# A change to a kernel

A Trainium2 kernel in Tile. Each change is traced through the code before it is run; then its result is given, and at the end why.

## The kernel

This version passes the check below. Parts that the changes do not touch are left out, as marked.

~~~python
from contextlib import ExitStack, nullcontext
import concourse.bass as bass
import concourse.tile as tile
from concourse import mybir
from concourse._compat import with_exitstack
from concourse.masks import make_identity
FP = mybir.dt.float32
BF = mybir.dt.bfloat16
I32 = mybir.dt.int32
AF = mybir.ActivationFunctionType
ALU = mybir.AluOpType
AX = mybir.AxisListType
PSUM = bass.MemoryType.PSUM
DRAM = bass.MemoryType.DRAM
P = 128
EPS = 1e-5
HC = 32
GT = 4
SB = 2
# ... lines 20 to 22 left out
TERMS = 3
# ... lines 24 to 30 left out
class Piece:
    def __init__(self, name, start, row, used, cap, first, second):
        self.name, self.start, self.row, self.used, self.n = name, start, row, used, row * P
        self.cap, self.first, self.second = cap, first, second
@with_exitstack
def kernel_body(
# ... lines 37 to 49 left out
    rw1,
    rb1,
    rw2,
    rb2,
    ew1,
    eb1,
    ew2,
    eb2,
    ew3,
    eb3,
    out,
):
    nc = tc.nc
    N, D = x.shape
    E = src.shape[0]
    H = gw1.shape[1]
    NX = rw2.shape[1]
    FH = ew1.shape[2]
    CB = D // P
    assert D == 2 * P and H == P and FH == D and rw1.shape[1] == P
    W = D + 2
    NTILE = -(-N // P)
    NGRP = -(-NTILE // GT)
    NBLK = -(-NTILE // SB)
# ... lines 74 to 83 stand in the diff
        per = hot.n * min(BN, N - blk * BN) / N
        def bound(k, sign):
            at = min(1.0, E / hot.n * (P * k / N) ** 0.5) * per
            return at + sign * 5 * at**0.5
        lo = 0 if d == 0 else int(bound(d, -1) // P)
        hi = -int(-bound(d + 1, 1) // P)
        return max(0, lo), min(hot.cap, hi)
    def rows_of(t):
        return min(P, N - t * P)
    def node_groups():
        for g in range(NGRP):
            t0 = g * GT
            nt = min(GT, NTILE - t0)
            rows = min(GT * P, N - t0 * P)
            if rows % P:
                assert nt == 1, "the rows that don't fill a tile make a group of their own"
            yield g, t0, nt, rows, min(P, rows)
    const = ctx.enter_context(tc.tile_pool(name="const", bufs=1))
    dram = ctx.enter_context(tc.tile_pool(name="dram", bufs=1, space=DRAM))
    y_rows = dram.tile([N, TERMS * W], BF, name="y_rows")
    table = dram.tile([TROWS, W], FP, name="table")
    xnT_d = dram.tile([NTILE, P, CB, P], FP, name="xnT_d")
    lists = {p.name: dram.tile([p.n + p.cap * P], FP, name=f"list_{p.name}") for p in pieces}
    yh = const.tile([P, HB, TERMS, W], BF, name="yh")
    kv = const.tile([P, CB, P], FP, name="kv")
    dn = const.tile([P, NTILE, 2], FP, name="dn")
    nc.vector.memset(dn, 0.0)
    ident = const.tile([P, P], FP, name="ident")
    make_identity(nc, ident)
    eps_t = const.tile([P, 1], FP, name="eps_t")
    nc.vector.memset(eps_t, EPS)
    ones = const.tile([P, P], FP, name="ones")
    nc.vector.memset(ones, 1.0)
    count = const.tile([P, BN], BF, name="count")
    nc.gpsimd.iota(count, pattern=[[1, BN]], base=0, channel_multiplier=0, allow_small_or_imprecise_dtypes=True)
    thr = const.tile([P, NTHR], FP, name="thr")
    nc.gpsimd.iota(thr, pattern=[[-BN, NTHR]], base=-BN, channel_multiplier=0, allow_small_or_imprecise_dtypes=True)
    nc.vector.tensor_scalar(thr, thr, 0.5, None, op0=ALU.add)
    first_d = const.tile([P, HOT], FP, name="first_d")
    nc.gpsimd.iota(first_d, pattern=[[P, HOT]], base=0, channel_multiplier=0, allow_small_or_imprecise_dtypes=True)
    def column(ap, n, name):
        t = const.tile([P, n], FP, name=name)
        with nc.allow_non_contiguous_dma(reason="a vector over partitions"):
            nc.scalar.dma_start(t, ap.rearrange("(n p) -> p n", p=P))
        return t
    def spread(ap, n, name):
        t = const.tile([P, n], FP, name=name)
        nc.scalar.dma_start(t, bass.AP(tensor=ap.tensor, offset=ap.offset, ap=[[0, P], [1, n]]))
# ... lines 132 to 138 stand in the diff
    sp_large = srt.__enter__()
    row_i = sp_small.tile([P, 1], I32, name="row_i")
    nc.gpsimd.iota(row_i, pattern=[[0, 1]], base=0, channel_multiplier=1)
    even = sp_small.tile([P, 1], I32, name="even")
    nc.vector.tensor_scalar(even, row_i, 31, BASE, op0=ALU.logical_shift_left, op1=ALU.bitwise_xor)
    odd = sp_small.tile([P, 1], I32, name="odd")
    nc.vector.tensor_scalar(odd, even, SIGN, None, op0=ALU.bitwise_xor)
    def pool_of(p):
        return sp_large if p.row == 1024 else sp_small
    cnts = const.tile([P, len(pieces), NTHR], FP, name="cnts")
    raw = {}
    for p in pieces:
        ends = []
        for nm, ap in (("src", src), ("dst", dst)):
            t = pool_of(p).tile([P, p.row], I32, name=f"{nm}_{p.name}")
            if p.used < P:
                nc.vector.memset(t, (1 << LOW) - 1 if nm == "src" else 0)
            nc.sync.dma_start(
                t[: p.used], ap[p.start : p.start + p.used * p.row].rearrange("(p t) -> p t", p=p.used)
            )
            ends.append(t)
# ... lines 160 to 214 left out
    def turned(p, k, name, back):
        o = pool_of(p).tile([P, max(p.row, P)], FP, name=f"{name}_{p.name}", bufs=2)
        if p.row < P:
            ps = sq_ps.tile([P, 4 * P], FP, name="turn")
# ... lines 219 to 222 left out
        for c0 in range(0, p.row, 4 * P):
            ps = sq_ps.tile([P, 4 * P], FP, name="turn")
# ... lines 225 to 255 left out
    def sort(p, between=()):
        k = keys_of(p)
        yield 3.0 * p.row, 0
        k = yield from rows_sorted(p, k)
        for step_between in between:
            step_between()
        for m in range(1, 8):
            k = yield from merged(p, k, m)
        nc.sync.dma_start(lists[p.name][: p.n].rearrange("(p t) -> p t", p=P), k)
        nc.sync.dma_start(lists[p.name][p.n :].rearrange("(p t) -> p t", p=P), pad[:, : p.cap])
    def counts(i):
        p = pieces[i]
        junk = pool_of(p).tile([P, p.row], BF, name=f"junk_{p.name}")
        for b in range(NTHR):
            nc.scalar.activation(
                junk, raw[p.name][0], AF.Sign, bias=thr[:, b : b + 1], accum_out=cnts[:, i, b : b + 1]
            )
            yield 0, 60 + 1.1 * p.row
    starts = const.tile([P, len(pieces), NBLK], I32, name="starts")
    nc.vector.memset(starts, 0)
    def starts_of(i0, i1):
        n = i1 - i0
        ps = sq_ps.tile([P, 4 * P], FP, name="turn")
        pc = ps[:, : n * NTHR]
        nc.tensor.matmul(pc, ones, cnts[:, i0:i1], start=True, stop=True)
        for i in range(i0, i1):
            nc.vector.tensor_scalar(
                starts[:, i, 1:], pc[:, (i - i0) * NTHR : (i - i0 + 1) * NTHR], -0.5, 0.5 * pieces[i].n,
                op0=ALU.mult, op1=ALU.add,
            )
    xn_pool = tc.tile_pool(name="xn", bufs=1, side="right")
    xnp = xn_pool.__enter__()
    xn_all = xnp.tile([P, NTILE, D], FP, name="xn_all")
    gw1_t = const.tile([P, CB, H], FP, name="gw1_t")
    nc.scalar.dma_start(gw1_t, gw1.rearrange("(c p) h -> p c h", p=P))
    gb1_t = column(gb1, 1, "gb1_t")
    gw2_t = const.tile([P, 1], FP, name="gw2_t")
    nc.scalar.dma_start(gw2_t, gw2)
    gb2_t = spread(gb2, 1, "gb2_t")
    klw_t = column(klw.rearrange("h o c -> (h o c)"), CB, "klw_t")
    klb_t = column(klb.rearrange("h o c -> (h o c)"), CB, "klb_t")
    vlw_t = spread(vlw, D, "vlw_t")
    vlb_t = spread(vlb, D, "vlb_t")
    n_ps = tc.tile_pool(name="n_ps", bufs=1, space=PSUM)
    p_n = n_ps.__enter__()
    n_work = tc.tile_pool(name="n_work", bufs=1, side="right")
    nw = n_work.__enter__()
# ... lines 303 to 308 stand in the diff
        mv = nw.tile([P, NTILE, 2], FP, name="mv")
        nc.vector.memset(mv[:, NTILE - 1], 1.0)
        for t in range(NTILE):
            r = rows_of(t)
            st = nw.tile([P, 6], FP, name="st", bufs=2)
            nc.vector.bn_stats(st[:r], xn_all[:r, t])
            nc.vector.bn_aggr(mv[:r, t], st[:r])
            yield 500, 0
        nc.scalar.activation(rstd_n, mv[:, :, 1], AF.Sqrt, bias=eps_t)
        yield 0, 2500
# ... lines 319 to 324 stand in the diff
            for j in range(nt):
                nc.scalar.activation(
                    xg[:, j], xg[:, j], AF.Identity,
                    scale=rstd_n[:r, t0 + j : t0 + j + 1], bias=shift_n[:r, t0 + j : t0 + j + 1],
                )
            yield 0, 1600
            xnT = nw.tile([P, GT, CB, P], FP, name=f"xnT{line}")
            turns = [sq_ps.tile([P, GT * P], FP, name="turn") for _ in range(CB)]
            for c, pT in enumerate(turns):
                for j in range(nt):
                    nc.tensor.transpose(pT[:, j * P : j * P + r], xg[:, j, c * P : (c + 1) * P], ident[:r, :r])
            for c, pT in enumerate(turns):
                nc.scalar.copy(xnT[:, :nt, c, :r], pT[:, :rows].rearrange("p (t n) -> p t n", n=r))
            nc.sync.dma_start(
                xnT_d[t0 : t0 + nt, :, :, :r].rearrange("t p c n -> p t c n"), xnT[:, :nt, :, :r]
            )
            yield 0, 2500
            ph = p_n.tile([P, GT * P], FP, name=f"ph{line}")
            for c in range(CB):
# ... lines 344 to 350 stand in the diff
            for j in range(nt):
                nc.tensor.matmul(ph[:r, j : j + 1], hT[:, j * P : j * P + r], gw2_t, start=True, stop=True)
# ... lines 353 to 358 stand in the diff
                ys = nw.tile([P, GT, TERMS, W], BF, name=f"ys{line}")
            ysr = ys[:r, :nt]
            rest = nw.tile([P, GT, W], FP, name=f"rest{line}")
# ... lines 362 to 367 stand in the diff
            nc.vector.tensor_tensor(rest[:r, :nt, D], w[:r, :nt], ysr[:, :, 0, D], op=ALU.subtract)
            for j in range(nt):
                nc.vector.scalar_tensor_tensor(
                    rest[:r, j, :D], xg[:, j], w[:r, j : j + 1], ysr[:, j, 0, :D], op0=ALU.mult, op1=ALU.subtract
# ... lines 372 to 377 stand in the diff
                ysr.rearrange("p t k w -> p t (k w)"),
            )
            yield 1200, 0
    class Line:
        def __init__(self, steps, before=()):
            self.steps, self.before, self.due, self.open = steps, before, 0.0, True
    clock = [0.0]
    def run(lines, until=None):
        while True:
            ready = [a for a in lines if a.open and not any(b.open for b in a.before)]
            if not ready or (until is not None and clock[0] >= until):
                break
            due = [a for a in ready if a.due <= clock[0]]
            if not due:
                clock[0] = min(a.due for a in ready)
                continue
            a = due[0]
            try:
                busy, wait = next(a.steps)
                clock[0] += busy
                a.due = clock[0] + wait
            except StopIteration:
                a.open = False
        if until is not None:
# ... lines 402 to 422 stand in the diff
    hp1 = ctx.enter_context(tc.tile_pool(name="e_h", bufs=16))
    csp = ctx.enter_context(tc.tile_pool(name="e_c", bufs=HELD))
    def window_load(blk, ps, name):
        wt = wn.tile([sum(p.cap for p in ps), P], FP, name=f"wt_{name}")
        c0 = 0
        for p in ps:
            at = nc.sync.value_load(starts[0:1, pieces.index(p), blk : blk + 1], min_val=0, max_val=p.n)
            nc.sync.dma_start(
                wt[c0 : c0 + p.cap], lists[p.name][bass.ds(at, p.cap * P)].rearrange("(j q) -> j q", q=P)
# ... lines 432 to 434 left out
    def window_keys(wt, name):
        n = wt.shape[0]
        pT = p_t.tile([P, GT * P], FP, name="pT")
        nc.tensor.transpose(pT[:, :n], wt, ident[:n, :n])
        keys = wn.tile([P, n], I32, name=f"keys_{name}")
        nc.scalar.copy(keys.bitcast(FP), pT[:, :n])
        return keys, n
    def cold_window(wt):
        keys, n = window_keys(wt, "a")
        dsts = wn.tile([P, n], I32, name="dsts")
        nc.vector.tensor_scalar(dsts, keys, (1 << LOW) - 1, None, op0=ALU.bitwise_and)
        srcs = wn.tile([P, n], I32, name="srcs")
# ... lines 447 to 451 left out
    for blk in range(NBLK):
# ... lines 453 to 462 left out
    class Cold:
# ... lines 464 to 476 left out
        def make(self):
            blk, half, j, _, _ = steps_c[self.made]
# ... lines 479 to 481 left out
            if (blk, j) not in self.gts:
                gt = gp.tile([P, TERMS, W], BF, name="gt")
                nc.gpsimd.indirect_dma_start(
                    out=gt.rearrange("p k w -> p (k w)"),
                    out_offset=None,
                    in_=y_rows,
                    in_offset=bass.IndirectOffsetOnAxis(ap=dsts[:, j : j + 1], axis=0),
                )
                self.gts[blk, j] = gt
            hot1 = hp1.tile([P, P], BF, name="hot1")
            nc.vector.tensor_scalar(
                hot1, count[:, half * P : (half + 1) * P], loc[:, j : j + 1], None, op0=ALU.is_equal
# ... lines 494 to 496 left out
        def step(self):
            while self.made < min(len(steps_c), self.done + AHEAD):
                self.make()
            blk, half, j, start, stop = steps_c[self.done]
            if start:
                self.pu = p_u.tile([P, W], FP, name="pu")
            hot1, gt = self.hot.pop(self.done), self.gts[blk, j]
            for k in range(TERMS):
                nc.tensor.matmul(
                    self.pu, hot1, gt[:, k], start=(start and k == 0), stop=(stop and k == TERMS - 1)
                )
            if stop:
                cs = csp.tile([P, W], FP, name="cs")
                nc.scalar.copy(cs, self.pu)
# ... lines 511 to 516 stand in the diff
    h_work = tc.tile_pool(name="h_work", bufs=2, side="right")
# ... lines 518 to 564 stand in the diff
            s_row = p_t.tile([P, GT * P], FP, name="pT")
            nc.tensor.transpose(s_row[:, :P], gs[:, P : P + 1].to_broadcast([P, P]), ident)
            vw, vb = vlw_t[:, c * P : (c + 1) * P], vlb_t[:, c * P : (c + 1) * P]
            a = hw.tile([P, P], FP, name=f"kva{c}", bufs=1)
            nc.vector.tensor_tensor(a, gs[:, :P], vw, op=ALU.mult)
            nc.vector.scalar_tensor_tensor(a, vb, gs[:, P : P + 1], a, op0=ALU.mult, op1=ALU.add)
            nc.vector.tensor_scalar(a, a, klw_t[:, c : c + 1], None, op0=ALU.mult)
            b = hw.tile([P, P], FP, name=f"kvb{c}", bufs=1)
            nc.vector.tensor_tensor(b, s_row[:, :P], vw, op=ALU.mult)
            nc.vector.scalar_tensor_tensor(b, vb, float(N), b, op0=ALU.mult, op1=ALU.add)
            nc.vector.scalar_tensor_tensor(a, b, klb_t[:, c : c + 1], a, op0=ALU.mult, op1=ALU.add)
            nc.vector.scalar_tensor_tensor(a, a, 1.0 / N, one_head, op0=ALU.mult, op1=ALU.mult)
            nc.vector.tensor_tensor(kv[:, c, :], a, ident, op=ALU.add)
            yield 2000, 0
    def equal_keys():
        here = hw.tile([P, hot.row], FP, name="here", bufs=1)
# ... lines 581 to 587 stand in the diff
        nc.vector.tensor_tensor(here, here, there, op=ALU.is_equal)
        nc.vector.tensor_reduce(worst[:, 1:2], here, axis=AX.X, op=ALU.max)
# ... lines 590 to 600 stand in the diff
            cold_edges.step()
            clock[0] += 200.0
            due = max(due + 1300.0, clock[0])
            run(beside, due)
# ... lines 605 to 635 stand in the diff
    p_h = ctx.enter_context(tc.tile_pool(name="h_ps", bufs=2, space=PSUM))
    def bank():
        return p_x.tile([P, GT * P], FP, name="px")
    def bank_h():
        return p_h.tile([P, GT * P], FP, name="ph")
    F32NS, BFNS = 1.67, 112.0
    hot_wt = {}
    def hot_counts(blk):
        if not hot_wt:
            hot_wt[blk] = window_load(blk, [hot], "b")
        keys, n = window_keys(hot_wt.pop(blk), "b")
        if blk + 1 < NBLK:
            hot_wt[blk + 1] = window_load(blk + 1, [hot], "b")
        hi = op1.tile([P, n], I32, name="hi")
        nc.vector.tensor_scalar(hi, keys, 18, 31, op0=ALU.logical_shift_right, op1=ALU.bitwise_and)
        lo = op1.tile([P, n], I32, name="lo")
        nc.vector.tensor_scalar(lo, keys, BN - 1, None, op0=ALU.bitwise_and)
        loc = op1.tile([P, n], FP, name="hloc")
        nc.vector.tensor_scalar(loc, hi, float(-blk), float(BN), op0=ALU.add, op1=ALU.mult)
        nc.vector.tensor_tensor(loc, loc, lo, op=ALU.add)
        rd = op1.tile([P, n], I32, name="rd")
        nc.vector.tensor_scalar(rd, keys, 8, 1023, op0=ALU.logical_shift_right, op1=ALU.bitwise_and)
        rdl = op1.tile([P, HOT, n], FP, name="rdl")
        nc.vector.tensor_tensor(
            rdl,
            rd[:, None, :].to_broadcast([P, HOT, n]),
            first_d[:, :, None].to_broadcast([P, HOT, n]),
            op=ALU.subtract,
        )
        yield 0, 0
        cn = op1.tile([P, HOT, BN], BF, name="cn")
        todo = [(d, j) for d in range(HOT) for j in range(*hot_range(blk, d))]
        made, matrices = {}, []
        for i, (d, j) in enumerate(todo):
            while len(matrices) < min(len(todo), i + 6):
                d1, j1 = todo[len(matrices)]
                if j1 not in made:
                    made[j1] = ohp.tile([P, BN], BF, name="to")
                    nc.vector.tensor_scalar(made[j1], count, loc[:, j1 : j1 + 1], None, op0=ALU.is_equal)
                fr = ohp.tile([P, P], BF, name="fr")
                nc.vector.tensor_scalar(fr, count[:, :P], rdl[:, d1, j1 : j1 + 1], None, op0=ALU.is_equal)
                matrices.append(fr)
            if i == 0:
                yield 0, 3000.0
            j0, j1 = hot_range(blk, d)
            if j == j0:
                pa = bank_h()[:, :BN]
            nc.tensor.matmul(pa, matrices[i], made[j], start=(j == j0), stop=(j == j1 - 1))
            if j == j1 - 1:
                nc.scalar.copy(cn[:, d], pa)
# ... lines 686 to 694 stand in the diff
                for k in range(TERMS):
                    nc.tensor.matmul(
                        pu[:, :W],
                        cn[:, d, s * P : (s + 1) * P],
                        yh[:, d, k],
                        start=(d == 0 and k == 0),
                        stop=(d == HOT - 1 and k == TERMS - 1),
# ... lines 702 to 707 stand in the diff
        nc.vector.tensor_scalar(dn[:r, t, :], cs[:r, D:], 1e-12, None, op0=ALU.max)
# ... lines 709 to 720 stand in the diff
            for c in range(CB):
                nc.tensor.matmul(
                    pm[:r, c * P : (c + 1) * P], xT[:, j, c, :r], kv[:, c, :], start=True, stop=True
                )
            nc.vector.tensor_tensor(u[:r, j, :], pm[:r, :D], u[:r, j, :], op=ALU.add)
            yield 2 * P * F32NS, 2 * P * F32NS
    def before_experts(u, nt, rows, r, kept):
        mv = wk.tile([P, GT, 2], FP, name="mv")
# ... lines 729 to 733 left out
        rstd = wk.tile([P, GT], FP, name="rstd")
        nc.scalar.activation(rstd[:r, :nt], mv[:r, :nt, 1], AF.Sqrt, bias=eps_t[:r])
        nc.vector.reciprocal(rstd[:r, :nt], rstd[:r, :nt])
        f = wk.tile([P, GT, D], FP, name="f", bufs=1)
        for j in range(nt):
            nc.vector.tensor_scalar(
                f[:r, j, :], u[:r, j, :], mv[:r, j, 0:1], rstd[:r, j : j + 1], op0=ALU.subtract, op1=ALU.mult
# ... lines 741 to 743 left out
        fT = wk.tile([P, CB, GT * P], FP, name="fT")
        for c in range(CB):
            pT = bank()
# ... lines 747 to 750 left out
        ph = bank()
# ... lines 752 to 770 left out
        nc.vector.tensor_reduce(mx, lg, axis=AX.X, op=ALU.max)
# ... lines 772 to 775 left out
        nc.vector.tensor_reduce(se, pr, axis=AX.X, op=ALU.add)
# ... lines 777 to 808 left out
    def experts(u, nt, rows, r, kept, into, started=lambda: None):
        fT, gate = kept
        pT = bank()
# ... lines 812 to 819 left out
        for j0 in range(0, nt, 2):
# ... lines 821 to 827 left out
        def layer(name, w, bias, e, ins):
            h = hp.tile([P, CB, GT * P], FP, name=name)
            made[name, e] = h
            for f in range(CB):
                ph = bank()
# ... lines 833 to 842 left out
                nc.scalar.activation(h[:, f, :rows], ph[:, :rows], AF.Relu, bias=bc)
        def last(e):
            h2 = made.pop(("h2", e))
            for j0 in range(0, nt, 2):
                po, js = pair(j0)
                for j in js:
                    for c in range(CB):
                        nc.tensor.matmul(
                            po[:r, j - j0],
                            h2[:, c, j * P : j * P + r],
                            ew_t[2][:, e, c, :],
                            start=(c == 0),
                            stop=(c == CB - 1),
                        )
                    yield CB * D * F32NS
                for j in js:
                    nc.vector.scalar_tensor_tensor(
                        acc[:r, j, :], po[:r, j - j0], gate[:r, j, e : e + 1], acc[:r, j, :], op0=ALU.mult, op1=ALU.add
                    )
        made = {}
        for i in range(NX + 2):
            if i < NX:
                yield from layer("h1", ew_t[0], eb1_t, i, fT)
            if 1 <= i <= NX:
                yield from layer("h2", ew_t[1], eb2_t, i - 1, made.pop(("h1", i - 1)))
# ... lines 868 to 885 stand in the diff
                load(g)
        def to_sums(self):
            for g, (_, t0, nt, rows, r) in enumerate(groups):
                while g not in nodes:
                    yield None
                u, xT = nodes[g]
                yield from node_terms(u, xT, nt, r)
                self.terms = g
                self.next_load()
                for blk in range(t0 // SB, -(-(t0 + nt) // SB)):
                    while min(NTILE, (blk + 1) * SB) - 1 not in cold_edges.sums:
                        yield None
                    yield from hot_sums(blk, u)
                while self.ended < g - 2:
                    yield None
                kept[g] = []
                self.chain.append((g, before_experts(u, nt, rows, r, kept[g])))
        def to_experts(self):
            for g, (_, t0, nt, rows, r) in enumerate(groups):
# ... lines 905 to 934 left out
    ALL = 1.1 * NTILE / GT * (64 * GT * P * F32NS + 2 * (45 * BFNS + 2 * HOT * TERMS * BFNS) + GT * 2 * P * F32NS)
    SHARE = 0.8
    with tc.manual_schedule(engines=ORDERED):
        work = Work()
        credit = 0.0
        while cold_edges.done < len(steps_c):
            if len(cold_edges.sums) < HELD - 2:
                cold_edges.step()
                work.now += TERMS * BFNS
                credit += max(0.0, (work.left - LAST) / (len(steps_c) - cold_edges.done + 1))
            else:
                credit = max(credit, 1000.0)
            while credit > 0:
                took = work.step()
                if took is None:
                    credit = 0.0
                    break
                credit -= took
        while work.ended < last_group:
# ... lines 954 to 964 stand in the diff
    nc.tensor.matmul(total[:, 0:1], ones, found, start=True, stop=True)
    nc.vector.tensor_scalar(worst[:, 2:3], total[:, 0:1], float(E), None, op0=ALU.not_equal)
    any_here = wk.tile([P, 1], FP, name="any_here")
    nc.vector.tensor_reduce(any_here, worst, axis=AX.X, op=ALU.max)
    nc.tensor.matmul(total[:, 1:2], ones, any_here, start=True, stop=True)
    any_bad = wk.tile([P, 1], FP, name="any_bad")
    nc.vector.tensor_scalar(any_bad, total[:, 1:2], 1.0, None, op0=ALU.min)
    nc.vector.tensor_copy(bad, any_bad)
    def edges_again(e0, r):
        s_i = op1.tile([P, 1], I32, name="hi")
        d_i = op1.tile([P, 1], I32, name="lo")
        for t_sb, ends in ((s_i, src), (d_i, dst)):
            nc.sync.dma_start(t_sb[:r], ends[bass.ds(e0, r)].rearrange("(p t) -> p t", t=1))
        s_f = op1.tile([P, 1], FP, name="hloc")
        nc.vector.tensor_copy(s_f[:r], s_i[:r])
        same = bank()
        nc.tensor.transpose(same[:r, :r], s_f[:r].to_broadcast([r, r]), ident[:r, :r])
        eq = hp1.tile([P, P], BF, name="hot1")
        nc.vector.tensor_scalar(eq[:r, :r], same[:r, :r], s_f[:r], None, op0=ALU.is_equal)
        dup = wk.tile([P, GT * P], FP, name="rh", bufs=1)
        nc.vector.tensor_tensor(dup[:r, :r], eq[:r, :r], before[:r, :r], op=ALU.mult)
        cnt = op1.tile([P, 1], FP, name="rdl")
        nc.vector.tensor_reduce(cnt[:r], dup[:r, :r], axis=AX.X, op=ALU.max)
# ... lines 988 to 991 left out
        gt = gp.tile([P, TERMS, W], BF, name="gt")
        nc.gpsimd.indirect_dma_start(
            out=gt[:r].rearrange("p k w -> p (k w)"),
            out_offset=None,
            in_=y_rows,
            in_offset=bass.IndirectOffsetOnAxis(ap=d_i[:r], axis=0),
        )
        ps = bank()
        for k in range(TERMS):
            nc.tensor.matmul(ps[:r, :W], eq[:r, :r], gt[:r, k], start=(k == 0), stop=(k == TERMS - 1))
        sm = csp.tile([P, W], FP, name="cs")
        nc.scalar.copy(sm[:r], ps[:r, :W])
        nc.gpsimd.indirect_dma_start(
            out=table,
            out_offset=bass.IndirectOffsetOnAxis(ap=row[:r], axis=0),
            in_=sm[:r],
            in_offset=None,
            compute_op=ALU.add,
        )
    def nodes_again(t, r):
        u, xT = node_load(1, r, x[bass.ds(t * P, r)], xnT_d[bass.ds(t, 1)])
        for _ in node_terms(u, xT, 1, r):
            pass
        cs = csp.tile([P, W], FP, name="cs")
# ... lines 1016 to 1018 left out
        for _ in before_experts(u, 1, r, r, parts):
            pass
        for _ in experts(u, 1, r, r, parts, out[bass.ds(t * P, r)]):
            pass
    with tc.If(nc.values_load(bad[0:1, 0:1], min_val=0, max_val=1) > 0):
        zero = csp.tile([P, W], FP, name="cs")
# ... lines 1025 to 1058 left out
_OUTS = [((6250, 256), "float32")]
def kernel(**inputs):
# ... lines 1061 to 1067 left out
    for name in _INS:
        a = _np.ascontiguousarray(inputs[name])
        arrays[f"in_{name}_dram"] = a
        args.append(nc.dram_tensor(f"in_{name}_dram", a.shape, _mybir.dt.from_np(a.dtype), kind="ExternalInput").ap())
    for i, (shape, dtype) in enumerate(_OUTS):
        dt = _mybir.dt.from_np(_np.dtype(dtype))
        args.append(nc.dram_tensor(f"out_{i}_dram", shape, dt, kind="ExternalOutput").ap())
# ... lines 1075 to 1077 left out
    got = tuple(r.results[0][f"out_{i}_dram"] for i in range(len(_OUTS)))
    return got[0]
~~~

## The check

Each version is built for the chip and then run in the instruction-level simulator with its race detector on. The run must end, and the outputs must be finite and agree with the reference within bounds. A version can fail by a data race, a semaphore race, a deadlock, NaN or inf, wrong values, a read of memory that it has not written, or a refusal by the build. The simulator fills memory that was never written with NaN and refuses most reads of bytes that still belong to an earlier tile. Tile gives a tile its slot at its first write; tiles of one tag take their slots in the order in which the code first writes them, while other ready work may be reordered; a deadlock over slots is found when the kernel is built.

## Change 1, to the kernel above

~~~diff
--- before.py
+++ after.py
@@ -74,10 +74,11 @@
     TROWS = -(-(N + P) // P) * P
     BN = SB * P
     assert N < 1 << LOW
-    cold = [Piece("a", 65536, 1024, P, 44, 23, 19), Piece("c", 196608, 32, (E - 196608) // 32, 2, 2, 0)]
+    cold = [Piece("a", 65536, 1024, P, 44, 23, 19)]
     hot = Piece("b", 0, 512, P, 23, 23, 0)
     pieces = cold + [hot]
-    assert E == 196608 + cold[1].used * 32
+    FEW = 196608
+    NFEW = -(-(E - FEW) // P)
     HOT = 6
     NTHR = NBLK - 1
     def hot_range(blk, d):
@@ -132,7 +133,7 @@
         return t
     p_u = ctx.enter_context(tc.tile_pool(name="e_pu", bufs=2, space=PSUM))
     p_t = ctx.enter_context(tc.tile_pool(name="e_pt", bufs=1, space=PSUM))
-    sps = tc.tile_pool(name="s_ps", bufs=3, space=PSUM)
+    sps = tc.tile_pool(name="s_ps", bufs=2, space=PSUM)
     sq_ps = sps.__enter__()
     sp_small = ctx.enter_context(tc.tile_pool(name="srt", bufs=1))
     srt = tc.tile_pool(name="srt_a", bufs=1)
@@ -303,6 +304,29 @@
     groups = list(node_groups())
     for g, t0, nt, rows, r in groups:
         nc.sync.dma_start(xn_all[:r, t0 : t0 + nt], x[t0 * P : t0 * P + rows].rearrange("(t p) d -> p t d", p=r))
+    few = []
+    for nm, ap in (("src_c", src), ("dst_c", dst)):
+        t = nw.tile([P, NFEW], I32, name=nm)
+        whole = (E - FEW) // P
+        nc.sync.dma_start(t[:, :whole], ap[FEW : FEW + whole * P].rearrange("(p t) -> p t", t=whole))
+        if E > FEW + whole * P:
+            rest = E - FEW - whole * P
+            nc.sync.dma_start(t[:rest, whole:], ap[FEW + whole * P :].rearrange("(p t) -> p t", t=1))
+        few.append(t)
+    few_f = nw.tile([P, NFEW], FP, name="few_f")
+    few_eq = nw.tile([P, NFEW, P], BF, name="few_eq")
+    few_n = nw.tile([P, NFEW], FP, name="few_n")
+    few_row = nw.tile([P, NFEW], I32, name="few_row")
+    nc.vector.memset(few_n, 0.0)
+    before = const.tile([P, P], BF, name="before")
+    other = const.tile([P, 1], FP, name="other")
+    nc.gpsimd.iota(other, pattern=[[0, 1]], base=N, channel_multiplier=1, allow_small_or_imprecise_dtypes=True)
+    nc.gpsimd.iota(before, pattern=[[1, P]], base=0, channel_multiplier=-1, allow_small_or_imprecise_dtypes=True)
+    nc.vector.tensor_scalar(before, before, 0.0, None, op0=ALU.is_lt)
+    zero = nw.tile([P, W], FP, name="zero")
+    nc.vector.memset(zero, 0.0)
+    for t in range(TROWS // P):
+        nc.sync.dma_start(table[t * P : (t + 1) * P], zero)
     rstd_n = nw.tile([P, NTILE], FP, name="rstd_n")
     shift_n = nw.tile([P, NTILE], FP, name="shift_n")
     def deviations():
@@ -319,6 +343,76 @@
         nc.vector.reciprocal(rstd_n, rstd_n)
         nc.vector.scalar_tensor_tensor(shift_n, mv[:, :, 0], -1.0, rstd_n, op0=ALU.mult, op1=ALU.mult)
         yield 600, 500
+    hsq = const.tile([P, NTILE, D // HC], FP, name="hsq")
+    one_head = const.tile([P, P], FP, name="one_head")
+    centre = const.tile([P, P], FP, name="centre")
+    head_of = const.tile([P, P // HC], FP, name="head_of")
+    nc.vector.memset(hsq, 1.0)
+    nc.vector.memset(one_head, 0.0)
+    nc.vector.memset(head_of, 0.0)
+    for h in range(P // HC):
+        nc.vector.memset(one_head[h * HC : (h + 1) * HC, h * HC : (h + 1) * HC], 1.0)
+        nc.vector.memset(head_of[h * HC : (h + 1) * HC, h : h + 1], 1.0)
+    nc.vector.scalar_tensor_tensor(centre, one_head, -1.0 / HC, ident, op0=ALU.mult, op1=ALU.add)
+    HB4 = P // HC
+    dev_ps = [p_u.tile([P, GT * P], FP, name="pu") for _ in range(2)]
+    dv = p_n.tile([P, GT * P], FP, name="dv")
+    def few_equals():
+        nc.vector.tensor_copy(few_f, few[0])
+        for i0, k, r in [(i, min(4, whole - i), P) for i in range(0, whole, 4)] + [(i, 1, E - FEW - i * P) for i in range(whole, NFEW)]:
+            for j in range(k):
+                nc.tensor.transpose(
+                    dv[:r, j * P : j * P + r], few_f[:r, i0 + j : i0 + j + 1].to_broadcast([r, r]), ident[:r, :r]
+                )
+            yield 0, 3000
+            same = dv[:r, : k * P].rearrange("p (t n) -> p t n", n=P)[:, :, :r]
+            nc.vector.tensor_tensor(
+                few_eq[:r, i0 : i0 + k, :r], same, few_f[:r, i0 : i0 + k, None].to_broadcast([r, k, r]), op=ALU.is_equal
+            )
+            dup = nw.tile([P, 4, P], BF, name="dup")
+            nc.vector.tensor_tensor(
+                dup[:r, :k, :r], few_eq[:r, i0 : i0 + k, :r], before[:r, None, :r].to_broadcast([r, k, r]), op=ALU.mult
+            )
+            nc.vector.tensor_reduce(few_n[:r, i0 : i0 + k], dup[:r, :k, :r], axis=AX.X, op=ALU.max)
+            yield 2000, 0
+        few_alt = nw.tile([P, NFEW], FP, name="few_alt")
+        nc.vector.tensor_scalar(few_alt, few_f, -1.0, other, op0=ALU.mult, op1=ALU.add)
+        nc.vector.tensor_tensor(few_alt, few_alt, few_n, op=ALU.mult)
+        nc.vector.tensor_tensor(few_row, few_alt, few_f, op=ALU.add)
+        yield 300, 0
+    def few_edges():
+        got = {}
+        def gather(i):
+            if i < NFEW:
+                r = min(P, E - FEW - i * P)
+                gt = nw.tile([P, TERMS, W], BF, name="gt_c", bufs=3)
+                nc.gpsimd.indirect_dma_start(
+                    out=gt[:r].rearrange("p k w -> p (k w)"),
+                    out_offset=None,
+                    in_=y_rows,
+                    in_offset=bass.IndirectOffsetOnAxis(ap=few[1][:r, i : i + 1], axis=0),
+                )
+                got[i] = r, gt
+        gather(0)
+        gather(1)
+        for i in range(NFEW):
+            gather(i + 2)
+            yield 0, 4500
+            r, gt = got.pop(i)
+            ps = p_t.tile([P, GT * P], FP, name="pT")
+            for k in range(TERMS):
+                nc.tensor.matmul(
+                    ps[:r, :W], few_eq[:r, i, :r], gt[:r, k], start=(k == 0), stop=(k == TERMS - 1)
+                )
+            sm = nw.tile([P, W], FP, name="sm", bufs=3)
+            nc.scalar.copy(sm[:r], ps[:r, :W])
+            nc.gpsimd.indirect_dma_start(
+                out=table,
+                out_offset=bass.IndirectOffsetOnAxis(ap=few_row[:r, i : i + 1], axis=0),
+                in_=sm[:r],
+                in_offset=None,
+                compute_op=ALU.add,
+            )
     def node_rows(line):
         for g, t0, nt, rows, r in groups[line::2]:
             xg = xn_all[:r, t0 : t0 + nt]
@@ -344,7 +438,9 @@
                 nc.tensor.matmul(
                     ph[:, :rows], gw1_t[:, c, :], xnT[:, :nt, c, :r], start=(c == 0), stop=(c == CB - 1)
                 )
-            yield 0, 3000
+            yield 0, 2500
+            dev = dev_ps[line]
+            nc.tensor.matmul(dev[:, :rows], centre, xnT[:, :nt, 0, :r], start=True, stop=True)
             hT = nw.tile([P, GT * P], FP, name=f"hT{line}")
             nc.scalar.activation(hT[:, :rows], ph[:, :rows], AF.Relu, bias=gb1_t)
             ph = p_n.tile([P, GT * P], FP, name=f"ph{line}")
@@ -353,6 +449,9 @@
             yield 0, 1500
             w = nw.tile([P, GT], FP, name=f"w{line}")
             nc.scalar.activation(w[:r, :nt], ph[:r, :nt], AF.Sigmoid, bias=gb2_t[:r])
+            sq = nw.tile([P, CB, GT * P], FP, name=f"sq{line}")
+            nc.scalar.activation(sq[:, 0, :rows], dev[:, :rows], AF.Square)
+            nc.tensor.matmul(dev[:, :rows], centre, xnT[:, :nt, 1, :r], start=True, stop=True)
             if t0 + nt <= HB:
                 ys = yh[:, t0 : t0 + nt]
             else:
@@ -362,6 +461,13 @@
             for j in range(nt):
                 nc.scalar.activation(ysr[:, j, 0, :D], xg[:, j], AF.Copy, scale=w[:r, j : j + 1])
             yield 0, 2200
+            nc.scalar.activation(sq[:, 1, :rows], dev[:, :rows], AF.Square)
+            for j in range(nt):
+                for c in range(CB):
+                    nc.tensor.matmul(
+                        ph[:r, P + (j * CB + c) * HB4 : P + (j * CB + c + 1) * HB4],
+                        sq[:, c, j * P : j * P + r], head_of, start=True, stop=True,
+                    )
             nc.vector.memset(ys[:, :nt, 0, D + 1 :], 1.0)
             nc.vector.memset(rest[:, :nt, D + 1 :], 0.0)
             nc.vector.tensor_copy(ysr[:, :, 0, D], w[:r, :nt])
@@ -372,6 +478,9 @@
                 )
             nc.scalar.copy(ysr[:, :, 1], rest[:r, :nt])
             yield 2000, 1500
+            nc.vector.tensor_copy(
+                hsq[:r, t0 : t0 + nt].rearrange("p t h -> p (t h)"), ph[:r, P : P + nt * CB * HB4]
+            )
             nc.vector.tensor_tensor(ysr[:, :, 2], rest[:r, :nt], ysr[:, :, 1], op=ALU.subtract)
             nc.sync.dma_start(
                 y_rows[t0 * P : t0 * P + rows].rearrange("(t p) w -> p t w", p=r),
@@ -402,21 +511,22 @@
             clock[0] = max(clock[0], until)
     ORDERED = {getattr(mybir.EngineType, e) for e in ("PE", "DVE", "Activation", "Pool", "SP")}
     line_s = Line(counts(0))
-    line_t = Line(counts(1), before=[line_s])
+    line_t = Line(few_equals(), before=[line_s])
     line_d = Line(deviations())
-    lines_y = [Line(node_rows(i), before=[line_d, line_t]) for i in range(2)]
-    line_c = Line(sort(cold[1]))
-    line_a = Line(sort(cold[0], [lambda: starts_of(0, 2)]))
-    line_u = Line(counts(2), before=lines_y)
+    lines_y = [Line(node_rows(i), before=[line_d]) for i in range(2)]
+    line_c = Line(few_edges(), before=lines_y + [line_t])
+    line_a = Line(sort(cold[0], [lambda: starts_of(0, 1)]))
+    line_u = Line(counts(1), before=lines_y)
     line_b = Line(sort(hot))
     with tc.manual_schedule(engines=ORDERED):
         clock[0] = 4000.0
-        run([line_s, line_t, line_a], 20000.0)
-        first_lines = [line_s, line_t, line_d] + lines_y + [line_c, line_a]
+        run([line_s, line_a], 20000.0)
+        first_lines = [line_s, line_d] + lines_y + [line_c, line_t, line_a]
         while any(a.open for a in first_lines):
             run(first_lines + [line_u, line_b], clock[0] + 1000.0)
     n_work.__exit__(None, None, None)
     srt.__exit__(None, None, None)
+    xn_pool.__exit__(None, None, None)
     ncold = sum(p.cap for p in cold)
     wn = ctx.enter_context(tc.tile_pool(name="e_w", bufs=3))
     gp = ctx.enter_context(tc.tile_pool(name="e_g", bufs=GBUF))
@@ -511,6 +621,41 @@
                 self.sums[blk * SB + half] = cs
             self.done += 1
             return blk
+    wp = ctx.enter_context(tc.tile_pool(name="x_w", bufs=1, side="right"))
+    rw1_t = wp.tile([P, CB, P], FP, name="rw1_t")
+    nc.scalar.dma_start(rw1_t, rw1.rearrange("(c p) h -> p c h", p=P))
+    rw2_t = wp.tile([P, NX], FP, name="rw2_t")
+    nc.scalar.dma_start(rw2_t, rw2)
+    rb1_t = column(rb1, 1, "rb1_t")
+    rb2_t = spread(rb2, NX, "rb2_t")
+    eb1_t = column(eb1.rearrange("e h -> (e h)"), NX * CB, "eb1_t")
+    eb2_t = column(eb2.rearrange("e h -> (e h)"), NX * CB, "eb2_t")
+    eb3_t = wp.tile([NX, D], FP, name="eb3_t")
+    nc.scalar.dma_start(eb3_t, eb3)
+    ew_t = []
+    for i in range(3):
+        ew_t.append(wp.tile([P, NX, CB, D], FP, name=f"ew{i}_t"))
+    def expert_loads():
+        for e in range(NX):
+            for t, w in zip(ew_t, (ew1, ew2, ew3)):
+                nc.scalar.dma_start(t[:, e], w[e].rearrange("(c p) h -> p c h", p=P))
+                yield 0, 4000
+    last_first = wp.tile([P, NX], FP, name="last_first")
+    nc.gpsimd.iota(
+        last_first, pattern=[[-1, NX]], base=NX, channel_multiplier=0, allow_small_or_imprecise_dtypes=True
+    )
+    up = ctx.enter_context(tc.tile_pool(name="x_u", bufs=2))
+    def node_load(nt, r, x_rows, xnT_rows):
+        u = up.tile([P, GT, D], FP, name="u")
+        nc.sync.dma_start(u[:r, :nt], x_rows.rearrange("(t p) d -> p t d", p=r))
+        xT = up.tile([P, GT, CB, P], FP, name="xT", bufs=1)
+        nc.sync.dma_start(xT[:, :nt, :, :r], xnT_rows[:, :, :, :r].rearrange("t p c n -> p t c n"))
+        return u, xT
+    nodes, kept = {}, {}
+    last_group = len(groups) - 1
+    def load(g):
+        _, t0, nt, rows, r = groups[g]
+        nodes[g] = node_load(nt, r, x[t0 * P : t0 * P + rows], xnT_d[t0 : t0 + nt])
     worst = const.tile([P, 3], FP, name="worst")
     most = const.tile([P, 1], I32, name="most")
     nc.vector.memset(worst, 0.0)
@@ -518,47 +663,52 @@
     hw = h_work.__enter__()
     NH = D // HC
     kv_ps = [p_n.tile([P, GT * P], FP, name=f"ph{c}") for c in range(CB)]
+    zs = [hw.tile([P, 2 * CB, P + 1], FP, name=f"z{i}", bufs=1) for i in range(2)]
     def heads():
+        nc.scalar.activation(hsq, hsq, AF.Sqrt, scale=1.0 / (HC - 1))
+        for z in zs:
+            nc.vector.memset(z[:, :, P:], 1.0)
+        yield 100, 1500
+        nc.vector.tensor_scalar(hsq, hsq, EPS, None, op0=ALU.add)
+        nc.vector.reciprocal(hsq, hsq)
+        xts = {}
+        def xt_load(g):
+            if g < len(groups):
+                _, t0, nt, rows, r = groups[g]
+                xts[g] = hw.tile([P, GT, CB, P], FP, name="xt")
+                nc.sync.dma_start(xts[g][:, :nt, :, :r], xnT_d[t0 : t0 + nt, :, :, :r].rearrange("t p c n -> p t c n"))
+        xt_load(0)
+        yield 1500, 3000
         for g, t0, nt, rows, r in groups:
-            k = nt * NH
-            xh = xn_all[:r, t0 : t0 + nt].rearrange("p t (h c) -> p (t h) c", c=HC)
-            hm = hw.tile([P, GT * NH], FP, name="hm")
-            nc.vector.tensor_reduce(hm[:r, :k], xh, axis=AX.X, op=ALU.add)
-            nc.vector.tensor_scalar(hm[:r, :k], hm[:r, :k], 1.0 / HC, None, op0=ALU.mult)
-            dev = hw.tile([P, GT * NH, HC], FP, name="dev")
-            nc.vector.tensor_tensor(
-                dev[:r, :k], xh, hm[:r, :k, None].to_broadcast([r, k, HC]), op=ALU.subtract
-            )
-            sq = hw.tile([P, GT * NH, HC], FP, name="sq", bufs=1)
-            nc.scalar.activation(sq[:r, :k], dev[:r, :k], AF.Square)
-            yield 2500, 1700
-            hs = hw.tile([P, GT * NH], FP, name="hs")
-            nc.vector.tensor_reduce(hs[:r, :k], sq[:r, :k], axis=AX.X, op=ALU.add)
-            nc.scalar.activation(hs[:r, :k], hs[:r, :k], AF.Sqrt, scale=1.0 / (HC - 1))
-            yield 1200, 1000
-            nc.vector.tensor_scalar(hs[:r, :k], hs[:r, :k], EPS, None, op0=ALU.add)
-            nc.vector.reciprocal(hs[:r, :k], hs[:r, :k])
-            z = hw.tile([P, GT * CB, P + 1], FP, name="z", bufs=1)
-            nc.vector.memset(z[:r, : nt * CB, P : P + 1], 1.0)
-            hb = P // HC
-            nc.vector.tensor_tensor(
-                z[:r, : nt * CB, :P].rearrange("p b (h c) -> p b h c", c=HC),
-                dev[:r, :k].rearrange("p (b h) c -> p b h c", h=hb),
-                hs[:r, :k].rearrange("p (b h) -> p b h", h=hb)[:, :, :, None].to_broadcast([r, nt * CB, hb, HC]),
-                op=ALU.mult,
-            )
-            for j in range(nt):
-                for c in range(CB):
-                    zc = z[:r, j * CB + c, :]
-                    nc.tensor.matmul(
-                        kv_ps[c][:, : P + 1], zc[:, :P], zc, start=(t0 + j == 0), stop=(t0 + j == NTILE - 1)
-                    )
-            yield 1700, 0
+            xt_load(g + 1)
+            xt = xts.pop(g)
+            for j0 in range(0, nt, 2):
+                k = min(2, nt - j0)
+                for j in range(k):
+                    for c in range(CB):
+                        nc.tensor.matmul(
+                            dv[:r, (j * CB + c) * P : (j * CB + c + 1) * P], xt[:, j0 + j, c, :r], centre,
+                            start=True, stop=True,
+                        )
+                yield 0, 1800
+                z = zs[j0 // 2]
+                nc.vector.tensor_tensor(
+                    z[:r, : k * CB, :P].rearrange("p b (h c) -> p b h c", c=HC),
+                    dv[:r, : k * CB * P].rearrange("p (b h c) -> p b h c", h=HB4, c=HC),
+                    hsq[:r, t0 + j0 : t0 + j0 + k].rearrange("p t (c h) -> p (t c) h", h=HB4)[:, :, :, None].to_broadcast(
+                        [r, k * CB, HB4, HC]
+                    ),
+                    op=ALU.mult,
+                )
+                for j in range(k):
+                    for c in range(CB):
+                        zc = z[:r, j * CB + c, :]
+                        t = t0 + j0 + j
+                        nc.tensor.matmul(
+                            kv_ps[c][:, : P + 1], zc[:, :P], zc, start=(t == 0), stop=(t == NTILE - 1)
+                        )
+                yield 700, 0
         yield 0, 3500
-        one_head = hw.tile([P, P], FP, name="one_head", bufs=1)
-        nc.vector.memset(one_head, 0.0)
-        for h in range(P // HC):
-            nc.vector.memset(one_head[h * HC : (h + 1) * HC, h * HC : (h + 1) * HC], 1.0)
         for c in range(CB):
             gs = hw.tile([P, P + 1], FP, name=f"gs{c}", bufs=1)
             nc.vector.tensor_copy(gs, kv_ps[c][:, : P + 1])
@@ -581,7 +731,7 @@
         there = hw.tile([P, hot.row], FP, name="there", bufs=1)
         nc.sync.dma_start(here, lists["b"][: hot.n].rearrange("(p t) -> p t", p=P))
         nc.sync.dma_start(there, lists["b"][256 : 256 + hot.n].rearrange("(p t) -> p t", p=P))
-        starts_of(2, 3)
+        starts_of(1, 2)
         nc.vector.tensor_reduce(most, raw["b"][1], axis=AX.X, op=ALU.max)
         nc.vector.tensor_scalar(worst[:, 0:1], most, float(HOT * P) - 0.5, None, op0=ALU.is_gt)
         yield 1500, 6000
@@ -590,11 +740,14 @@
         yield 1500, 0
     line_h = Line(heads())
     line_e = Line(equal_keys(), before=[line_u, line_b])
-    beside = [line_u, line_b, line_h, line_e]
+    line_w = Line(expert_loads())
+    beside = [line_w, line_u, line_b, line_h, line_e]
     with tc.manual_schedule(engines=ORDERED):
         cold_edges = Cold()
+        line_w.due = clock[0] + 15000.0
         run(beside, clock[0] + 9000.0)
         cold_edges.decode(0)
+        load(0)
         run(beside, clock[0] + 2000.0)
         due = clock[0]
         while any(a.open for a in beside):
@@ -605,31 +758,8 @@
     h_work.__exit__(None, None, None)
     n_ps.__exit__(None, None, None)
     sps.__exit__(None, None, None)
-    xn_pool.__exit__(None, None, None)
-    wp = ctx.enter_context(tc.tile_pool(name="x_w", bufs=1, side="right"))
-    rw1_t = wp.tile([P, CB, P], FP, name="rw1_t")
-    nc.scalar.dma_start(rw1_t, rw1.rearrange("(c p) h -> p c h", p=P))
-    rw2_t = wp.tile([P, NX], FP, name="rw2_t")
-    nc.scalar.dma_start(rw2_t, rw2)
-    rb1_t = column(rb1, 1, "rb1_t")
-    rb2_t = spread(rb2, NX, "rb2_t")
-    eb1_t = column(eb1.rearrange("e h -> (e h)"), NX * CB, "eb1_t")
-    eb2_t = column(eb2.rearrange("e h -> (e h)"), NX * CB, "eb2_t")
-    eb3_t = wp.tile([NX, D], FP, name="eb3_t")
-    nc.scalar.dma_start(eb3_t, eb3)
-    ew_t = []
-    for i, w in enumerate((ew1, ew2, ew3)):
-        t = wp.tile([P, NX, CB, D], FP, name=f"ew{i}_t")
-        for e in range(NX):
-            nc.scalar.dma_start(t[:, e], w[e].rearrange("(c p) h -> p c h", p=P))
-        ew_t.append(t)
-    last_first = wp.tile([P, NX], FP, name="last_first")
-    nc.gpsimd.iota(
-        last_first, pattern=[[-1, NX]], base=NX, channel_multiplier=0, allow_small_or_imprecise_dtypes=True
-    )
     ohp = ctx.enter_context(tc.tile_pool(name="o_h", bufs=8))
     op1 = ctx.enter_context(tc.tile_pool(name="o_w", bufs=2))
-    up = ctx.enter_context(tc.tile_pool(name="x_u", bufs=2, side="right"))
     wk = ctx.enter_context(tc.tile_pool(name="x_work", bufs=2, side="right"))
     hp = ctx.enter_context(tc.tile_pool(name="x_h", bufs=2, side="right"))
     p_x = ctx.enter_context(tc.tile_pool(name="x_ps", bufs=3, space=PSUM))
@@ -686,9 +816,13 @@
             yield BFNS, 300.0
         return cn
     def hot_sums(blk, u):
+        tiles = range(blk * SB, min(NTILE, (blk + 1) * SB))
+        tbs = {t: op1.tile([P, W], FP, name="tb") for t in tiles}
+        for t, tb in tbs.items():
+            nc.sync.dma_start(tb, table[t * P : (t + 1) * P])
         cn = yield from hot_counts(blk)
-        for s in range(min(SB, NTILE - blk * SB)):
-            t = blk * SB + s
+        for t in tiles:
+            s = t - blk * SB
             r = rows_of(t)
             pu = bank_h()
             for d in range(HOT):
@@ -702,6 +836,7 @@
                     )
                 yield 3 * BFNS, 3 * BFNS
             cs = cold_edges.sums.pop(t)
+            nc.vector.tensor_tensor(cs, cs, tbs[t], op=ALU.add)
             nc.vector.tensor_tensor(cs, pu[:, :W], cs, op=ALU.add)
             add_sums(u[:, t % GT], cs, t, r)
     def add_sums(u, cs, t, r):
@@ -709,12 +844,6 @@
         den = wk.tile([P, 1], FP, name="den")
         nc.vector.reciprocal(den[:r], dn[:r, t, 0:1])
         nc.vector.scalar_tensor_tensor(u[:r], cs[:r, :D], den[:r], u[:r], op0=ALU.mult, op1=ALU.add)
-    def node_load(nt, r, x_rows, xnT_rows):
-        u = up.tile([P, GT, D], FP, name="u")
-        nc.sync.dma_start(u[:r, :nt], x_rows.rearrange("(t p) d -> p t d", p=r))
-        xT = up.tile([P, GT, CB, P], FP, name="xT", bufs=1)
-        nc.sync.dma_start(xT[:, :nt, :, :r], xnT_rows[:, :, :, :r].rearrange("t p c n -> p t c n"))
-        return u, xT
     def node_terms(u, xT, nt, r):
         for j in range(nt):
             pm = bank_h()
@@ -868,18 +997,12 @@
             if i >= 2:
                 yield from last(i - 2)
         nc.sync.dma_start(into.rearrange("(t p) d -> p t d", p=r), acc[:r, :nt])
-    nodes, kept = {}, {}
-    last_group = len(groups) - 1
-    def load(g):
-        _, t0, nt, rows, r = groups[g]
-        nodes[g] = node_load(nt, r, x[t0 * P : t0 * P + rows], xnT_d[t0 : t0 + nt])
     class Work:
         def __init__(self):
             self.now, self.due, self.left = 0.0, 0.0, ALL
             self.sums, self.late, self.chain = self.to_sums(), self.to_experts(), []
             self.terms, self.ready, self.begun, self.ended = -1, -1, -1, -1
             self.time = [0.0, 0.0]
-            load(0)
         def next_load(self):
             g = max(nodes) + 1
             if g <= last_group and self.terms >= g - 1 and self.begun >= g - 2:
@@ -954,11 +1077,6 @@
             if work.step() is None:
                 work.spend(500.0)
     bad = const.tile([P, 1], I32, name="bad")
-    before = const.tile([P, P], FP, name="before")
-    other = const.tile([P, 1], FP, name="other")
-    nc.gpsimd.iota(other, pattern=[[0, 1]], base=N, channel_multiplier=1, allow_small_or_imprecise_dtypes=True)
-    nc.gpsimd.iota(before, pattern=[[1, P]], base=0, channel_multiplier=-1, allow_small_or_imprecise_dtypes=True)
-    nc.vector.tensor_scalar(before, before, 0.0, None, op0=ALU.is_lt)
     found = wk.tile([P, 1], FP, name="found")
     nc.vector.tensor_reduce(found, dn[:, :, 1], axis=AX.X, op=ALU.add)
     total = bank()
~~~

### Trace

1. Hunks in order.
- a. `cold` loses piece "c"; adds `FEW = 196608`, `NFEW`; the assert tying `E` to 32 goes.
- b. `s_ps` from 3 to 2 PSUM slots (tag `turn`).
- c. New `src_c`/`dst_c` loads, `few_f`, `few_eq`, `few_n`, `few_row`; `before` (now BF) and `other` move up; `table` is zeroed.
- d. New `hsq`, `centre`, `head_of`; `one_head` moves up from `heads`; `dev_ps` takes two `pu` tiles; `dv` in `n_ps`; generators `few_equals`, `few_edges`.
- e. `node_rows` gains `dev` matmuls, `sq`, head sums in `ph` columns from `P`, a copy to `hsq`.
- f. Lines rewired; `xn_pool` closes earlier.
- g. Expert weights, `x_u`, `node_load`, `load` move ahead of the second phase.
- h. `heads` reads `xnT_d`, uses `dv`, `zs`, `hsq`.
- i. `starts_of(1, 2)`; `line_w`; `load(0)` moves.
- j. `hot_sums` reads `table` into tag `tb`.
- k. Old definitions removed.

2. Sizes. The output is (6250, 256), so N = 6250, D = 256, W = 258, NTILE = 49, TROWS = 50 × 128 = 6400. E is not printed. The removed assert gives E − FEW = 32 × `used`. The tail `E - FEW - whole * P` is empty only when `used` is a multiple of 4. The change carries a tail load, a tail entry in `few_equals` and `r = min(P, E - FEW - i * P)`, written for one fixed input. E = 200000 (32 edges a node) fits the assert: `used` = 106, E − FEW = 3392, `whole` = 26, `rest` = 64, NFEW = 27. That value is an inference and is used below as such.

3. Who writes `few[0]` before its first read? The tile is `nw.tile([P, NFEW], I32, name=nm)`. Its writers are `dma_start(t[:, :whole], ...)`, all 128 partitions of columns 0 to 25, and `dma_start(t[:rest, whole:], ...)`, partitions 0 to 63 of column 26. No memset precedes them, unlike the piece loads, which have `if p.used < P: nc.vector.memset(t, ...)`. The first instruction of `few_equals` is `nc.vector.tensor_copy(few_f, few[0])`, with no slice: it reads 128 × 27 elements. Partitions 64 to 127 of column 26 have no writer under the name `src_c`. With a nonzero tail this is a read of unwritten bytes on every schedule. The copy is ordered behind the two DMAs, so it is no race.

4. What follows from those bytes? `few_f[64:, 26]` holds the converted fill. The transposes and `is_equal` use `[:r]` with r = 64, so they avoid it. `few_alt` and `few_row` are computed over the whole tile; `few_n` is zero there from its memset, and `few_row[64:, 26]` is junk. The scatter takes `few_row[:r, i : i + 1]` and the gather `few[1][:r, i : i + 1]`, so junk never becomes an offset. Outputs are untouched; the fault is the read itself. `few[1]` is read only on written rows.

5. PSUM banks in the first phase. `e_pu` 2 (`pu` now 512 fp32, still one bank each), `e_pt` 1, `s_ps` 2, `n_ps` with `ph0`, `ph1`, `dv` 3: total 8 of 8. Before: 2 + 1 + 3 + 2 = 8. The third phase is 2 + 1 + 3 + 2 = 8, unchanged. It fits.

6. Do two `turn` slots deadlock? `node_rows` takes `CB` = 2 `turn` tiles, writes both and copies both out before its next `yield`. `starts_of` takes one and releases it after its reads. The bodies of `turned` are left out; the printed loop takes one tile per trip. `dev_ps` holds both `pu` slots until the last `Square` of each line; `Cold.step` first writes `pu` in the second schedule, later in code order. `few_edges` uses the single `pT` slot: matmuls, then `nc.scalar.copy(sm[:r], ...)`, which frees it. `gt_c` has `bufs=3`: at trip i tiles i, i+1, i+2 are live, and `gather(i + 3)` is issued after the matmuls of trip i. Three slots suffice.

7. Accumulation in `ph`. The new matmuls write columns 128 + (j × 2 + c) × 4, up to 160, each `start=True, stop=True`. The Trainium skill, PSUM — Partial Sum Buffer, says a first matmul clears written-bits over the bank, not data. The gate values in columns 0 to 3 are complete and have been read by the sigmoid. The `hsq` copy reads columns 128 to 128 + nt × 8, all written on `:r`. Order (j, c, h) matches `hsq[t, c*4+h]`. `dv` also takes only single matmuls; `kv_ps` groups sit in `ph0` and `ph1`, one bank each.

8. Values in `heads`. `centre` = I − `one_head`/32 is symmetric, so `dev` and `dv` are the per-head deviations in both layouts. `hsq` is set to 1.0 first, so rows 106 to 127 of tile 48 are defined for the whole-tile `Sqrt`. `zs[j0 // 2]` takes 0 or 1; the last group has nt = 1, r = 106, `stop` at t = 48. Column `P` of both `zs` is set to 1.0. `xnT_d[..., :r]` reads only what `node_rows` stored.

9. Scatter into `table`. All 50 tiles are zeroed before. Duplicates in a column have `few_n` = 1, giving row N + partition, at most 6377 < 6400; indices in one DMA are unique, as the Trainium skill, DMA: Bandwidth & Descriptors, requires. Successive accumulating DMAs write the same `table` tile and are tracked as dependent. `tb` tiles: two per block in `o_w` with `bufs=2`, freed by the add into `cs`; rows 6250 to 6271 hold spill sums, but `add_sums` uses `[:r]`. The column mapping of `src_c` and `dst_c` is the same, so edge pairs stay matched.

10. SBUF. Expert weights (3 × NX × 2 KiB) now coexist with the second-phase pools, while `xn_all` (49 KiB) is freed earlier. `few_eq` adds about 6.75 KiB and `sq0`, `sq1` 4 KiB each to the first phase. NX, GBUF and HELD are left out, so no total can be formed. `x_u` is now opened on the left side after `e_c`, and `x_w` on the right after `n_work` and `xn` have closed and before `h_work`, which closes first.

11. Moved loads. `load(0)` fills `nodes[0]` before `Work`, so `max(nodes)` is defined. It reads `xnT_d` written in the first schedule. `line_b` and `line_u` use `sp_small`, which stays open.

12. Weighing. The slot counts, bank counts and arithmetic close. The one fault found is `nc.vector.tensor_copy(few_f, few[0])` reading the unwritten tail of the last column, certain on every schedule if E − FEW is not a multiple of 128, which the tail handling indicates. It executes early in the first phase. A space refusal at build would come before it but cannot be shown from the printed lines. A pass needs an empty tail or a tolerated int32 read. The forecast is a refused read of unwritten memory.

Verdict before the run: it reads memory that it has not written, or goes out of bounds (chance of passing: 17 in 100).

### Result

The version read memory that it had not written, or went out of bounds.

~~~text
RuntimeError: Attempt to read data for sbuf tensor src_c_158 (id: 34) accessed memory that's partially uninitialized
~~~

## Trying a fix

Step 3 found this fault: `src_c_158` is `few[0]`, and the unsliced `tensor_copy(few_f, few[0])` reads the tail column below `rest`, which no load writes. A repair must define those bytes; a memset before both loads also covers `dst_c`.

~~~diff
--- before.py
+++ after.py
@@ -308,4 +308,5 @@
     for nm, ap in (("src_c", src), ("dst_c", dst)):
         t = nw.tile([P, NFEW], I32, name=nm)
+        nc.vector.memset(t, 0)
         whole = (E - FEW) // P
         nc.sync.dma_start(t[:, :whole], ap[FEW : FEW + whole * P].rearrange("(p t) -> p t", t=whole))
~~~

The memset writes every element of `src_c` before the two loads overwrite the real edges, and Tile orders the overlapping writes, so the copy reads only defined bytes. No tile is added, so space is unchanged, and the build has already passed. The zeros stay outside every `[:r]` gather and scatter. The risk is a second fault in the untested parts: the accumulating scatters, `heads` with `hsq`, or `tb`. The bank and index arithmetic of those closes, which favours a pass. Chance of passing: 82 in 100.

The patched version passed the check.

The run confirms that the unwritten read is gone and that no later fault trips the check; the patched version was not run on a chip. No printed `[:r]` use takes the filled corner, so the memset only quiets the check and the outputs stay as they were. `dst_c` did not need it. The try said that a repair must define those bytes, which is too strict: the copy and the later whole-tile operations on `few_f`, `few_alt` and `few_row` could instead be cut to the rows that were loaded, which no run tested. A narrower place is `t[:, whole:]` when a tail exists; no run tested that.

## Why change 1 failed

The rule comes from the message: a read like this copy's is refused when part of its operand was never written, whatever is later done with the values. In the passing kernel these edges were piece "c", whose loads had a memset under `if p.used < P`. The whole-tile operations on `few_alt` and `few_row` are elementwise and the gathers, matmuls and scatters take only `[:r]` of the last column, so stale bytes would reach no offset or sum and only the checker objects (chip not run).

The trace in hindsight. Step 3 decided it, by listing the writers of `src_c` against the unsliced copy, and step 4's account of the unused corner holds by the printed slices. Step 2 rested on a guess, E = 200000. Its arithmetic holds (3392 = 26 × 128 + 64), and the result confirms a nonzero tail but not that value. Step 6 rested partly on the left-out bodies of `turned`. Step 9 assumed that Tile orders the accumulating DMAs on `table`; the patched version passed with the race detector on. Step 10 formed no total. The message is a refused data read, so the build accepted the SBUF space and the slot counts. It also settles step 12's doubt: this copy's int32 read of unwritten bytes is refused.

To carry over. When a change loads a ragged tail into part of a tile, as with `t[:rest, whole:]`, check each reader's slice against the bytes written. An unsliced read of the tile like this copy's must either be narrowed to those bytes or have a fill before it, even where the results of the extra rows are never used.
